# A change to a kernel

A Trainium2 kernel in raw Bass. Each change is traced through the code before it is run; then its result is given, and at the end why.

## The reference

~~~python
import numpy as np
import jax
import jax.numpy as jnp
def _softmax(x, axis=-1):
    return jax.nn.softmax(x, axis=axis)
def _gelu(x):
    return jax.nn.gelu(x, approximate=True)
def _silu(x):
    return jax.nn.silu(x)
def _sigmoid(x):
    return jax.nn.sigmoid(x)
def _layernorm(x, axis=-1, eps=1e-05):
    m = jnp.mean(x, axis=axis, keepdims=True)
    v = jnp.var(x, axis=axis, keepdims=True)
    return (x - m) / jnp.sqrt(v + eps)
def _scatter_add(tgt, idx, src, axis=0):
    return tgt.at[idx].add(src)
def _segment_sum(src, seg, n):
    return jax.ops.segment_sum(src, seg, n)
kernel_name = 'mk_seq_postln_d1_jaxref_r4_e7b352'
def setup_inputs(seed: int=0):
    np.random.seed(seed)
    _w = jnp.asarray
    def _L0_attn_setup():
        import jax, jax.numpy as jnp
        import numpy as np
        import math
        B, T, C = (64, 128, 256)
        LAYER_ID, N_LAYER = (6, 12)
        def _wkv(w, u, k, v):
            b, t, c = k.shape
            def step(carry, kv):
                aa, bb, pp = carry
                kt, vt = kv
                ww = u + kt
                q = jnp.maximum(pp, ww)
                e1 = jnp.exp(pp - q)
                e2 = jnp.exp(ww - q)
                y = (e1 * aa + e2 * vt) / (e1 * bb + e2)
                ww2 = pp + w
                q2 = jnp.maximum(ww2, kt)
                e1 = jnp.exp(ww2 - q2)
                e2 = jnp.exp(kt - q2)
                return ((e1 * aa + e2 * vt, e1 * bb + e2, q2), y)
            init = (jnp.zeros((b, c), k.dtype), jnp.zeros((b, c), k.dtype), jnp.full((b, c), -1e+38, k.dtype))
            _, ys = jax.lax.scan(step, init, (jnp.swapaxes(k, 0, 1), jnp.swapaxes(v, 0, 1)))
            return jnp.swapaxes(ys, 0, 1)
        key = jax.random.key(seed)
        k1, k2, k3, k4, k5 = jax.random.split(key, 5)
        r01 = LAYER_ID / N_LAYER
        r10 = 1.0 - r01
        i = jnp.arange(C, dtype=jnp.float32)
        ddd = i / C
        time_decay = -5.0 + 8.0 * (i / (C - 1)) ** (0.7 + 1.3 * r01)
        zigzag = ((jnp.arange(C) + 1) % 3 - 1).astype(jnp.float32) * 0.5
        time_first = jnp.full((C,), math.log(0.3), jnp.float32) + zigzag
        time_mix_k = (ddd ** r10).reshape(1, 1, C)
        time_mix_v = (ddd ** r10 + 0.3 * r01).reshape(1, 1, C)
        time_mix_r = (ddd ** (0.5 * r10)).reshape(1, 1, C)
        x = jax.random.normal(k1, (B, T, C), jnp.float32)
        Wk = jax.random.normal(k2, (C, C), jnp.float32) * 0.02
        Wv = jax.random.normal(k3, (C, C), jnp.float32) * 0.02
        Wr = jax.random.normal(k4, (C, C), jnp.float32) * 0.02
        Wo = jax.random.normal(k5, (C, C), jnp.float32) * 0.02
        return {'x': x, 'time_decay': time_decay, 'time_first': time_first, 'time_mix_k': time_mix_k, 'time_mix_v': time_mix_v, 'time_mix_r': time_mix_r, 'Wk': Wk, 'Wv': Wv, 'Wr': Wr, 'Wo': Wo}
    _L0_attn_in = _L0_attn_setup()
    def _L0_ffn_setup():
        import jax, jax.numpy as jnp
        import numpy as np
        DIM = 256
        HIDDEN = 768
        SCALE = 1.0 / 127.0
        def _dequant(w_int, dtype):
            return w_int.astype(dtype) * jnp.asarray(SCALE, dtype)
        key = jax.random.key(seed)
        k_x, k_g, k_u, k_d = jax.random.split(key, 4)
        x = jax.random.normal(k_x, (4, 512, DIM), dtype=jnp.float32)
        w_gate = jax.random.randint(k_g, (HIDDEN, DIM), -127, 128, dtype=jnp.int32)
        w_up = jax.random.randint(k_u, (HIDDEN, DIM), -127, 128, dtype=jnp.int32)
        w_down = jax.random.randint(k_d, (DIM, HIDDEN), -127, 128, dtype=jnp.int32)
        return {'x': x, 'w_gate': w_gate, 'w_up': w_up, 'w_down': w_down}
    _L0_ffn_in = _L0_ffn_setup()
    _d = {'L0_attn_x': _L0_attn_in['x'], 'L0_attn_time_decay': _L0_attn_in['time_decay'], 'L0_attn_time_first': _L0_attn_in['time_first'], 'L0_attn_time_mix_k': _L0_attn_in['time_mix_k'], 'L0_attn_time_mix_v': _L0_attn_in['time_mix_v'], 'L0_attn_time_mix_r': _L0_attn_in['time_mix_r'], 'L0_attn_Wk': _L0_attn_in['Wk'], 'L0_attn_Wv': _L0_attn_in['Wv'], 'L0_attn_Wr': _L0_attn_in['Wr'], 'L0_attn_Wo': _L0_attn_in['Wo'], 'L0_ffn_w_gate': _L0_ffn_in['w_gate'], 'L0_ffn_w_up': _L0_ffn_in['w_up'], 'L0_ffn_w_down': _L0_ffn_in['w_down']}
    _x0 = _d['L0_attn_x']
    _d['L0_attn_x'] = jax.random.normal(jax.random.fold_in(jax.random.key(seed), 1), (1, 4096, 256), dtype=_x0.dtype)
    del _x0
    return _d
def reference(L0_attn_x, L0_attn_time_decay, L0_attn_time_first, L0_attn_time_mix_k, L0_attn_time_mix_v, L0_attn_time_mix_r, L0_attn_Wk, L0_attn_Wv, L0_attn_Wr, L0_attn_Wo, L0_ffn_w_gate, L0_ffn_w_up, L0_ffn_w_down):
    def _L0_attn_ref(x, time_decay, time_first, time_mix_k, time_mix_v, time_mix_r, Wk, Wv, Wr, Wo):
        import jax, jax.numpy as jnp
        import numpy as np
        import math
        B, T, C = (64, 128, 256)
        LAYER_ID, N_LAYER = (6, 12)
        def _wkv(w, u, k, v):
            b, t, c = k.shape
            def step(carry, kv):
                aa, bb, pp = carry
                kt, vt = kv
                ww = u + kt
                q = jnp.maximum(pp, ww)
                e1 = jnp.exp(pp - q)
                e2 = jnp.exp(ww - q)
                y = (e1 * aa + e2 * vt) / (e1 * bb + e2)
                ww2 = pp + w
                q2 = jnp.maximum(ww2, kt)
                e1 = jnp.exp(ww2 - q2)
                e2 = jnp.exp(kt - q2)
                return ((e1 * aa + e2 * vt, e1 * bb + e2, q2), y)
            init = (jnp.zeros((b, c), k.dtype), jnp.zeros((b, c), k.dtype), jnp.full((b, c), -1e+38, k.dtype))
            _, ys = jax.lax.scan(step, init, (jnp.swapaxes(k, 0, 1), jnp.swapaxes(v, 0, 1)))
            return jnp.swapaxes(ys, 0, 1)
        xx = jnp.pad(x, ((0, 0), (1, 0), (0, 0)))[:, :-1]
        xk = x * time_mix_k + xx * (1.0 - time_mix_k)
        xv = x * time_mix_v + xx * (1.0 - time_mix_v)
        xr = x * time_mix_r + xx * (1.0 - time_mix_r)
        k = jnp.einsum('btc,dc->btd', xk, Wk)
        v = jnp.einsum('btc,dc->btd', xv, Wv)
        sr = jax.nn.sigmoid(jnp.einsum('btc,dc->btd', xr, Wr))
        w = -jnp.exp(time_decay)
        rwkv = sr * _wkv(w, time_first, k, v)
        return jnp.einsum('btc,dc->btd', rwkv, Wo)
    def _L0_ffn_ref(x, w_gate, w_up, w_down):
        import jax, jax.numpy as jnp
        import numpy as np
        DIM = 256
        HIDDEN = 768
        SCALE = 1.0 / 127.0
        def _dequant(w_int, dtype):
            return w_int.astype(dtype) * jnp.asarray(SCALE, dtype)
        wg = _dequant(w_gate, x.dtype)
        wu = _dequant(w_up, x.dtype)
        wd = _dequant(w_down, x.dtype)
        gate = jnp.einsum('bsd,hd->bsh', x, wg)
        up = jnp.einsum('bsd,hd->bsh', x, wu)
        h = jax.nn.silu(gate) * up
        return jnp.einsum('bsh,dh->bsd', h, wd)
    x = L0_attn_x
    x = _layernorm(x + _L0_attn_ref(x, L0_attn_time_decay, L0_attn_time_first, L0_attn_time_mix_k, L0_attn_time_mix_v, L0_attn_time_mix_r, L0_attn_Wk, L0_attn_Wv, L0_attn_Wr, L0_attn_Wo), axis=-1)
    x = _layernorm(x + _L0_ffn_ref(x, L0_ffn_w_gate, L0_ffn_w_up, L0_ffn_w_down), axis=-1)
    return x
_drawn_inputs = setup_inputs
def setup_inputs(seed=0):
    import zlib
    import numpy as np
    out = dict(_drawn_inputs(seed))
    spreads = {}
    factors = {'L0_attn_time_first': 8.0,
     'L0_attn_time_mix_k': 8.0,
     'L0_attn_time_mix_v': 5.546,
     'L0_attn_time_mix_r': 8.0,
     'L0_attn_Wk': 8.0,
     'L0_attn_Wr': 8.0}
    for name, (base, spread) in spreads.items():
        noise = np.random.default_rng([zlib.crc32(name.encode()), seed]).standard_normal(out[name].shape)
        drawn = base * np.exp(spread * noise) if base else spread * noise
        out[name] = jnp.asarray(drawn.astype(out[name].dtype))
    for name, factor in factors.items():
        out[name] = (out[name] * factor).astype(out[name].dtype)
    return out
~~~

## The kernel

This version passes the check below. Parts that the changes do not touch are left out, as marked.

~~~python
import concourse.bass as bass
from concourse import mybir
from contextlib import ExitStack
def rwkv_swiglu_kernel(nc: bass.Bass, xT: bass.AP, x: bass.AP, params: bass.AP, wk: bass.AP, wv: bass.AP,
                       wr: bass.AP, wo: bass.AP, wg: bass.AP, wu: bass.AP, wd: bass.AP, out: bass.AP):
    f32 = mybir.dt.float32
    f32r = mybir.dt.float32r
    i32 = mybir.dt.int32
    ALU = mybir.AluOpType
    ACT = mybir.ActivationFunctionType
    P = 128
    T, C = x.shape
    H = wd.shape[0]
    N = 512
    NC = T // N + 1
    CH = C // P
    NT = N // P
    NM = H // P
    NP = NM - 2
    NH = 3
    SCALE = 1.0 / 127.0
    EPS = 1e-5
    EXACT = 4096.0
    START = -1e38
    DECAY, FIRST, MIX = 0, 1, 2
    K, V, R = range(3)
    IN_NEW, IN_OLD, OUT_OLD, OUT_NEW = range(4)
    xT_v = xT.rearrange("(h p) t -> p h t", p=P)
    x_v = x.rearrange("(n p) c -> p n c", p=P)
    out_v = out.rearrange("(n p) c -> p n c", p=P)
    ctx = ExitStack()
    with ctx:
        def sb(name, shape, dt=f32):
            return ctx.enter_context(nc.sbuf_tensor(name, shape, dt))
        def ps(name, shape):
            return ctx.enter_context(nc.psum_tensor(name, shape, f32))
        def sem(name):
            return ctx.enter_context(nc.semaphore(name))
        xt = sb("xt", [P, CH, N + 1])
        xt0 = sb("xt0", [P, CH, N // 2 + 1])
        xrow = sb("xrow", [P, NT, C])
        par = sb("par", [P, 5, CH])
        decay = sb("decay", [P, CH])
        neg_decay = sb("neg_decay", [P, CH])
        eps = sb("eps", [P, 1])
        wkT = sb("wkT", [P, CH, C])
        wrT = sb("wrT", [P, CH, C])
        wvT = sb("wvT", [P, CH, C])
        woT = sb("woT", [P, CH, C])
        wg_i = sb("wg_i", [P, CH, H], i32)
        wu_i = sb("wu_i", [P, CH, H], i32)
# ... lines 52 to 64 left out
        ident = sb("ident", [P, P])
        dx = sb("dx", [P, CH, N])
        mix = sb("mix", [P, 3, CH, N])
        pmax = sb("pmax", [P, CH, N + 1])
        state = sb("state", [P, 2, CH, N + 1])
        gap = sb("gap", [P, CH, N])
        wts = sb("wts", [P, 4, CH, N])
        kv = sb("kv", [P, CH, N])
        num = sb("num", [P, CH, N])
        num2 = sb("num2", [P, CH, N])
        den = sb("den", [P, CH, N])
        recv = sb("recv", [P, CH, N])
        rwkv = sb("rwkv", [P, CH, N])
# ... lines 78 to 102 left out
        bank_a = ps("bank_a", [P, 2, N])
        bank_b = ps("bank_b", [P, 2, N])
        bank_c = ps("bank_c", [P, 2, N])
        bank_d = ps("bank_d", [P, 2, N])
# ... lines 107 to 116 left out
        xt0_in = sem("xt0_in")
        xt_in = sem("xt_in")
        xrow_in = sem("xrow_in")
        stored = sem("stored")
        decay_exp = sem("decay_exp")
        decay_ready = sem("decay_ready")
        consts_ready = sem("consts_ready")
        zeros_ready = sem("zeros_ready")
        ident_zero = sem("ident_zero")
        ident_ready = sem("ident_ready")
        state_zero = sem("state_zero")
        wg_ready = sem("wg_ready")
        wu_ready = sem("wu_ready")
# ... lines 130 to 146 left out
        k_ready = sem("k_ready")
# ... lines 148 to 151 left out
        gap_ready = sem("gap_ready")
        args_ready = sem("args_ready")
        wts_ready = sem("wts_ready")
        state_carried = sem("state_carried")
        bb_ready = sem("bb_ready")
        kv_ready = sem("kv_ready")
        aa_ready = sem("aa_ready")
        den_part = sem("den_part")
        den_ready = sem("den_ready")
        num_parts = sem("num_parts")
        num_ready = sem("num_ready")
        ln_ready = sem("ln_ready")
        rec_ready = sem("rec_ready")
        recv_ready = sem("recv_ready")
# ... lines 166 to 195 left out
        def first(c):
            return isinstance(c, int) and c == 0
        def last(c):
            return isinstance(c, int) and c == NC - 1
        def steps(c):
            return N // 2 if isinstance(c, int) and c in (0, NC - 1) else N
        def start(c):
            return 0 if first(c) else c * N - N // 2
        def x1_of(c):
            return x1_last if last(c) else x1
        def gate_bank(c):
            return bank_c if last(c) else bank_a
        def up_bank(c):
            return bank_d if last(c) else bank_b
        def halved(c):
            return N // steps(c)
        def share(c, i, h):
            return CH + 1 if isinstance(c, int) and (c, i, h) == (2, R, 0) else 1
        @block.sync
        def _(sp):
            def rows(c):
                return bass.ds(0 if first(c) else c * NT - NT // 2, steps(c) // P)
            def load_xt(c):
                if not (isinstance(c, int) and c == 1):
                    sp.wait_ge(mixed, (c - 1) * (3 * CH))
                sp.dma_start(xt[:, :, 0:steps(c) + 1],
                             xT_v[:, :, bass.ds(start(c), steps(c) + 1)]).then_inc(xt_in, 16)
            def load_xrow(c):
                if not first(c):
                    sp.wait_ge(res1_ready, c * 2)
                sp.dma_start(xrow[:, 0:steps(c) // P, :],
                             x_v[:, rows(c), :]).then_inc(xrow_in, 16)
            def store(c):
                sp.wait_ge(y_ready, c * NT + NT)
                sp.dma_start(out_v[:, rows(c), :], y[:, 0:steps(c) // P, :]).then_inc(stored, 16)
            def store_half(c, b):
                sp.wait_ge(y_ready, c * NT + 2 * b + 2)
                sp.dma_start(out_v[:, bass.ds(c * NT - NT // 2 + 2 * b, 2), :],
                             y[:, 2 * b:2 * b + 2, :]).then_inc(stored, 16)
            def store_last():
                c = NC - 1
                sp.wait_ge(y_last_ready, steps(c) // P)
                sp.dma_start(out_v[:, rows(c), :], y_last[:, :, :]).then_inc(stored, 16)
            sp.dma_start(xt0[:, :, :], xT_v[:, :, 0:steps(0) + 1]).then_inc(xt0_in, 16)
            sp.dma_start(wkT[:, :, :], wk.rearrange("(h p) d -> p h d", p=P)).then_inc(wk_in, 16)
            load_xt(1)
            sp.dma_start(wg_i[:, :, :], wg.rearrange("(h p) n -> p h n", p=P)).then_inc(wg_in, 16)
            sp.dma_start(wu_i[:, :, :], wu.rearrange("(h p) n -> p h n", p=P)).then_inc(wu_in, 16)
            sp.dma_start(wd_i[:, :, :], wd.rearrange("(m p) c -> p m c", p=P)).then_inc(wd_in, 16)
            sp.dma_start(woT[:, :, :], wo.rearrange("(h p) d -> p h d", p=P)).then_inc(wo_in, 16)
            load_xrow(0)
            load_xt(2)
            load_xrow(1)
            def loads_and_store(c):
                load_xt(c)
                load_xrow(c - 1)
                store(c - 3)
            loads_and_store(3)
            with sp.Fori(4, NC - 1) as c:
                loads_and_store(c)
            loads_and_store(NC - 1)
            load_xrow(NC - 1)
            store(NC - 3)
            store_half(NC - 2, 0)
            store_half(NC - 2, 1)
            store_last()
            sp.wait_ge(stored, 16 * (NC + 1))
        @block.gpsimd
        def _(pool):
            def diff(c, h):
                if h == 0:
                    pool.wait_ge(xt_in, c * 16)
                n = steps(c)
                nc.gpsimd.tensor_tensor(dx[:, h, 0:n], xt[:, h, 1:n + 1], xt[:, h, 0:n],
                                        ALU.subtract).then_inc(dx_ready, 1)
            def mixing(c, i, h):
                pool.wait_ge(dx_scaled, (c - 1) * (3 * CH) + (i * CH + h + 1))
                n = steps(c)
                nc.gpsimd.tensor_tensor(mix[:, i, h, 0:n], mix[:, i, h, 0:n], xt[:, h, 0:n],
                                        ALU.add).then_inc(mixed, share(c, i, h))
            def numerator(c, h):
                pool.wait_ge(num_parts, c * CH + (h + 1))
                n = steps(c)
                nc.gpsimd.tensor_tensor(num[:, h, 0:n], num[:, h, 0:n], num2[:, h, 0:n],
                                        ALU.add).then_inc(num_ready, 1)
            def low_part(c, m):
                pool.wait_ge(hhi_ready, c * NM + (m + 1))
                if not first(c):
                    pool.wait_ge(ffn_ready, c * 2)
                n = steps(c)
                nc.gpsimd.tensor_tensor(hlo[:, m, 0:n], hid[:, m % NH, 0:n], hhi[:, m, 0:n].bitcast(f32),
                                        ALU.subtract).then_inc(hlo_ready, 1)
            def mix_v2():
                pool.wait_ge(dx_scaled, 3 * CH)
                diff(2, 0)
                diff(2, 1)
                pool.wait_ge(v_ready, 2 * CH)
                for h in range(CH):
                    pool.wait_ge(dx_ready, CH + h + 1)
                    nc.gpsimd.tensor_scalar(mix[:, V, h, :], dx[:, h, :], par[:, MIX + V, h:h + 1], None,
                                            ALU.mult).then_inc(v2_scaled, 1)
                    pool.wait_ge(v2_scaled, h + 1)
                    nc.gpsimd.tensor_tensor(mix[:, V, h, :], mix[:, V, h, :], xt[:, h, 0:N],
                                            ALU.add).then_inc(v2_mixed, 1)
            def mix_chunk(c, which=range(3)):
                if not (isinstance(c, int) and c == 2):
                    diff(c, 0)
                    diff(c, 1)
                for i in which:
                    for h in range(CH):
                        mixing(c, i, h)
            def round_(j, ffn, nxt):
# ... lines 308 to 316 left out
                if nxt:
                    mix_chunk(j + 1, (K, R) if isinstance(j, int) and j == 1 else range(3))
            nc.gpsimd.memset(ident[:, :], 0.0).then_inc(ident_zero, 1)
            pool.wait_ge(ident_zero, 1)
            nc.gpsimd.affine_select(out=ident[:, :], in_=ident[:, :], compare_op=ALU.not_equal, fill=1.0, base=0,
                                    pattern=[[-1, P]], channel_multiplier=1).then_inc(ident_ready, 1)
            for h in range(CH):
                pool.wait_ge(r0_scaled, h + 1)
                nc.gpsimd.tensor_tensor(mix0[:, R, h, :], mix0[:, R, h, :], xt0[:, h, 0:steps(0)],
                                        ALU.add).then_inc(r0_mixed, 1)
            mix_chunk(1)
            pool.wait_ge(wd_in, 16)
            nc.gpsimd.tensor_copy(wd_r[:, :, :], wd_i[:, :, :]).then_inc(wd_ready, 1)
            mix_v2()
            pool.wait_ge(wide_ready, 1)
            any_wide = pool.value_load(wide[0:1, 0:1], min_val=0, max_val=1)
            with pool.If(any_wide == 1):
                pool.wait_ge(squares_ready, 6)
                pool.wait_ge(wg_ready, 1)
                pool.wait_ge(wu_ready, 1)
                for w_int, w_f32 in ((wg_i, wg_f), (wu_i, wu_f), (wd_i, wd_f)):
                    nc.gpsimd.tensor_copy(w_f32, w_int[:, :, :]).then_inc(ffn_w_f32_ready, 1)
            round_(1, True, True)
            round_(2, True, True)
            with pool.Fori(3, NC - 2) as j:
                round_(j, True, True)
            round_(NC - 2, True, True)
            round_(NC - 1, True, False)
            for m in range(NP):
                low_part(NC - 1, m)
        @block.scalar
        def _(sc):
            def weight(c, i, h):
                sc.wait_ge(args_ready, c * (4 * CH) + (h * 4 + i + 1))
                old = i in (IN_OLD, OUT_OLD)
                n = steps(c)
                nc.scalar.activation(wts[:, i, h, 0:n], wts[:, i, h, 0:n], ACT.Exp,
                                     scale=-1.0 if old else 1.0).then_inc(wts_ready, 1)
            def scale_dx(c, i, h):
                sc.wait_ge(dx_ready, (c - 1) * CH + (h + 1))
                if not (isinstance(c, int) and c == 1):
                    sc.wait_ge([k_ready, v_ready, r_ready][i], c * CH)
                n = steps(c)
                nc.scalar.activation(mix[:, i, h, 0:n], dx[:, h, 0:n], ACT.Copy,
                                     scale=par[:, MIX + i, h:h + 1]).then_inc(dx_scaled, share(c, i, h))
            def scale_chunk(c, which=range(3)):
                for i in which:
                    for h in range(CH):
                        scale_dx(c, i, h)
            def norm1(c):
# ... lines 367 to 371 left out
                for q in range(steps(c) // P):
                    nc.scalar.activation(x1_of(c)[:, q, :], res1[:, q, :], ACT.Identity, bias=shift1[:, q:q + 1],
                                         scale=rstd1[:, q:q + 1]).then_inc(x1_ready, halved(c))
            def norm2(c, rows):
                if 0 in rows:
# ... lines 377 to 379 left out
                for q in rows:
                    nc.scalar.activation(y[:, q, :], res2[:, q, :], ACT.Identity, bias=shift2[:, q:q + 1],
                                         scale=rstd2[:, q:q + 1]).then_inc(y_ready, halved(c))
            def log_den(c, h):
                sc.wait_ge(den_ready, c * CH + (h + 1))
                n = steps(c)
                nc.scalar.activation(den[:, h, 0:n], den[:, h, 0:n], ACT.Ln, scale=2.0).then_inc(ln_ready, 1)
            def reciprocal(c, h):
                sc.wait_ge(ln_ready, c * CH + (h + 1))
                n = steps(c)
                nc.scalar.activation(den[:, h, 0:n], den[:, h, 0:n], ACT.Exp, scale=-1.0).then_inc(rec_ready, 1)
            def receptance(c, h):
                sc.wait_ge(r_ready, c * CH + (h + 1))
                if not first(c):
                    sc.wait_ge(gated, c * CH)
                n = steps(c)
                nc.scalar.activation(recv[:, h, 0:n], bank_c[:, h, 0:n], ACT.Tanh, scale=0.5).then_inc(recv_ready, 1)
            def rstd(c, mv, lnv, rs, mv_ready, lnv_ready, rstd_ready):
                sc.wait_ge(mv_ready, c * NT + NT)
                nt = steps(c) // P
                nc.scalar.activation(lnv[:, 0:nt], mv[:, 0:nt, 1], ACT.Ln, bias=eps[:, 0:1]).then_inc(lnv_ready, 1)
                sc.wait_ge(lnv_ready, c + 1)
                nc.scalar.activation(rs[:, 0:nt], lnv[:, 0:nt], ACT.Exp, scale=-0.5).then_inc(rstd_ready, 1)
            def x1_high(c, h):
                sc.wait_ge(x1T_ready, c * CH + (h + 1))
                if not first(c):
                    sc.wait_ge(up_ready, c * NM)
                n = steps(c)
                nc.scalar.activation(x1hi[:, h, 0:n], bank_b[:, h, 0:n], ACT.Copy).then_inc(x1hi_ready, 1)
            def silu(c, m):
# ... lines 410 to 413 left out
                nc.scalar.activation(act[:, m % 2, 0:n], gate_bank(c)[:, m % 2, 0:n], ACT.Silu,
                                     scale=SCALE).then_inc(act_ready, 1)
            def hid_high(c, m):
                sc.wait_ge(hid_ready, c * NM + (m + 1))
                if not first(c):
                    sc.wait_ge(ffn_ready, c * 2)
                n = steps(c)
                nc.scalar.activation(hhi[:, m, 0:n], hid[:, m % NH, 0:n], ACT.Copy).then_inc(hhi_ready, 1)
# ... lines 422 to 448 left out
            def first_norm(j, nxt):
                rstd(j, mv1, lnv1, rstd1, mv1_ready, lnv1_ready, rstd1_ready)
                if first(j):
                    nc.scalar.activation(wu_r[:, :, :], wu_i[:, :, :], ACT.Copy).then_inc(wu_ready, 1)
                norm1(j)
                if not first(j) and not last(j):
                    rstd(j - 1, mv2, lnv2, rstd2, mv2_ready, lnv2_ready, rstd2_ready)
                if nxt and not first(j):
                    weights(j + 1, 0, range(2))
                x1_high(j, 0)
                x1_high(j, 1)
                if nxt and not first(j):
                    weights(j + 1, 0, range(2, 4))
                if nxt:
                    weights(j + 1, 1)
            def range_check():
                for n, (w_int, w_in, half) in enumerate(((wg_i, wg_in, 1), (wu_i, wu_in, 1), (wd_i, wd_in, NM // 2))):
                    sc.wait_ge(w_in, 16)
                    for i in range(2):
                        if n + i > 0:
                            sc.wait_ge(squares_ready, 2 * n + i)
                        w_half = w_int[:, i * half:(i + 1) * half, :].rearrange("p a b -> p (a b)")
                        nc.scalar.activation(y[:, :, :].rearrange("p a b -> p (a b)")[:, 0:H], w_half, ACT.Square,
                                             scale=1.0 / EXACT,
                                             accum_out=squares[:, 2 * n + i:2 * n + i + 1]).then_inc(squares_ready, 1)
            def weights(c, h, which=range(4)):
                for i in which:
                    weight(c, i, h)
            nc.scalar.dma_start(par[:, :, :], params).then_inc(par_in, 16)
            nc.scalar.dma_start(wvT[:, :, :], wv.rearrange("(h p) d -> p h d", p=P)).then_inc(wv_in, 16)
            nc.scalar.dma_start(wrT[:, :, :], wr.rearrange("(h p) d -> p h d", p=P)).then_inc(wr_in, 16)
            sc.preload_act_table_set("exp_and_others")
            sc.wait_ge(par_in, 16)
            nc.scalar.activation(decay[:, :], par[:, DECAY, :], ACT.Exp).then_inc(decay_exp, 1)
            for h in range(CH):
                sc.wait_ge(dx0_ready, h + 1)
                nc.scalar.activation(mix0[:, R, h, :], dx0[:, h, :], ACT.Copy,
                                     scale=par[:, MIX + R, h:h + 1]).then_inc(r0_scaled, 1)
            weights(0, 0)
            scale_chunk(1, [K])
# ... lines 489 to 520 left out
        def _(dve):
            def carry_max(c):
                if first(c):
                    return
                n = steps(c - 1)
                nc.vector.tensor_copy(pmax[:, :, 0:1], pmax[:, :, n:n + 1]).then_inc(pmax_carried, 1)
            def running_max(c, h):
                dve.wait_ge(k_ready, c * CH + (h + 1))
                if not first(c):
                    dve.wait_ge(pmax_carried, c)
                n = steps(c)
                nc.vector.tensor_tensor_scan(pmax[:, h, 1:n + 1], neg_decay[:, h:h + 1].broadcast_to([P, n]),
                                             bank_a[:, h, 0:n], pmax[:, h, 0:1], ALU.add,
                                             ALU.max).then_inc(pmax_ready, 1)
            def gaps(c, h):
                dve.wait_ge(pmax_ready, c * CH + (h + 1))
                n = steps(c)
                nc.vector.tensor_tensor(gap[:, h, 0:n], bank_a[:, h, 0:n], pmax[:, h, 0:n],
                                        ALU.subtract).then_inc(gap_ready, 1)
            def exp_args(c, h, which=range(4)):
                dve.wait_ge(gap_ready, c * CH + (h + 1))
                n = steps(c)
                for i in which:
                    s = decay[:, h:h + 1] if i in (IN_NEW, IN_OLD) else par[:, FIRST, h:h + 1]
                    op = ALU.max if i in (IN_OLD, OUT_OLD) else ALU.min
                    nc.vector.tensor_scalar(wts[:, i, h, 0:n], gap[:, h, 0:n], s, 0.0, ALU.add,
                                            op).then_inc(args_ready, 1)
            def weights_there(c, h):
                dve.wait_ge(wts_ready, c * (4 * CH) + (4 * h + 4))
            def carry_state(c):
                if first(c):
                    return
                n = steps(c - 1)
                nc.vector.tensor_copy(state[:, :, :, 0:1], state[:, :, :, n:n + 1]).then_inc(state_carried, 1)
            def scan_bb(c, h):
                weights_there(c, h)
                if not first(c):
                    dve.wait_ge(state_carried, c)
                n = steps(c)
                nc.vector.tensor_tensor_scan(state[:, 1, h, 1:n + 1], wts[:, IN_OLD, h, 0:n], wts[:, IN_NEW, h, 0:n],
                                             state[:, 1, h, 0:1], ALU.mult, ALU.add).then_inc(bb_ready, 1)
            def new_kv(c, h):
                dve.wait_ge(v_ready, c * CH + (h + 1))
                n = steps(c)
                nc.vector.tensor_tensor(kv[:, h, 0:n], wts[:, IN_NEW, h, 0:n], bank_d[:, h, 0:n],
                                        ALU.mult).then_inc(kv_ready, 1)
            def scan_aa(c, h):
                dve.wait_ge(kv_ready, c * CH + (h + 1))
                n = steps(c)
                nc.vector.tensor_tensor_scan(state[:, 0, h, 1:n + 1], wts[:, IN_OLD, h, 0:n], kv[:, h, 0:n],
                                             state[:, 0, h, 0:1], ALU.mult, ALU.add).then_inc(aa_ready, 1)
            def den_old(c, h):
                dve.wait_ge(bb_ready, c * CH + (h + 1))
                if not first(c):
                    dve.wait_ge(rwkv_ready, c * CH)
                n = steps(c)
                nc.vector.tensor_tensor(den[:, h, 0:n], wts[:, OUT_OLD, h, 0:n], state[:, 1, h, 0:n],
                                        ALU.mult).then_inc(den_part, 1)
            def den_sum(c, h):
                dve.wait_ge(den_part, c * CH + (h + 1))
                n = steps(c)
                nc.vector.tensor_tensor(den[:, h, 0:n], den[:, h, 0:n], wts[:, OUT_NEW, h, 0:n],
                                        ALU.add).then_inc(den_ready, 1)
            def num_old(c, h):
                dve.wait_ge(aa_ready, c * CH + (h + 1))
                n = steps(c)
                nc.vector.tensor_tensor(num[:, h, 0:n], wts[:, OUT_OLD, h, 0:n], state[:, 0, h, 0:n], ALU.mult)
            def num_new(c, h):
                n = steps(c)
                nc.vector.tensor_tensor(num2[:, h, 0:n], wts[:, OUT_NEW, h, 0:n], bank_d[:, h, 0:n],
                                        ALU.mult).then_inc(num_parts, 1)
            def numerator(c, h):
                dve.wait_ge(num_parts, c * CH + (h + 1))
                n = steps(c)
                nc.vector.tensor_tensor(num[:, h, 0:n], num[:, h, 0:n], num2[:, h, 0:n],
                                        ALU.add).then_inc(num_ready_dve, 1)
            def gate_num(c, h):
                if first(c):
                    dve.wait_ge(num_ready_dve, h + 1)
                elif last(c):
                    dve.wait_ge(num_ready_dve, CH + h + 1)
                else:
                    dve.wait_ge(num_ready, (c - 1) * CH + (h + 1))
                dve.wait_ge(recv_ready, c * CH + (h + 1))
                n = steps(c)
                nc.vector.scalar_tensor_tensor(out=num[:, h, 0:n], in0=recv[:, h, 0:n], scalar=1.0, in1=num[:, h, 0:n],
                                               op0=ALU.add, op1=ALU.mult).then_inc(gated, 1)
            def divide(c, h):
                dve.wait_ge(gated, c * CH + (h + 1))
# ... lines 610 to 613 left out
                nc.vector.tensor_tensor(rwkv[:, h, 0:n], num[:, h, 0:n], den[:, h, 0:n],
                                        ALU.mult).then_inc(rwkv_ready, 1)
            def row_stats(c, res, stats, res_ready, stats_ready, tiles=None):
                for q in tiles or range(steps(c) // P):
                    if q % 2 == 0:
                        dve.wait_ge(res_ready, c * 2 + halved(c) * (q // 2 + 1))
                    nc.vector.bn_stats(stats[:, q, :], res[:, q, :]).then_inc(stats_ready, halved(c))
            def mean_var(c, stats, mv, mv_ready):
                for q in range(steps(c) // P):
                    nc.vector.bn_aggr(mv[:, q, :], stats[:, q, :]).then_inc(mv_ready, halved(c))
            def residual1_stats(c):
# ... lines 625 to 627 left out
                for b in range(2 // halved(c)):
                    dve.wait_ge(attn_ready, c * 2 + halved(c) * (b + 1))
                    nc.vector.tensor_tensor(res1[:, 2 * b:2 * b + 2, :], attn[:, 2 * b:2 * b + 2, :],
                                            xrow[:, 2 * b:2 * b + 2, :], ALU.add).then_inc(res1_ready, halved(c))
                    row_stats(c, res1, stats1, res1_ready, stats1_ready, (2 * b, 2 * b + 1))
            def norm_rows(c, out, res, mv, rs, rstd_ready, ready, count):
                dve.wait_ge(rstd_ready, c + 1)
                for q in range(steps(c) // P):
                    nc.vector.tensor_scalar(out[:, q, :], res[:, q, :], mv[:, q, 0:1], rs[:, q:q + 1],
                                            ALU.subtract, ALU.mult).then_inc(ready, count)
            def shift_rows1(c):
                dve.wait_ge(rstd1_ready, c + 1)
                nt = steps(c) // P
                nc.vector.scalar_tensor_tensor(out=shift1[:, 0:nt], in0=mv1[:, 0:nt, 0], scalar=-1.0, in1=rstd1[:, 0:nt],
                                               op0=ALU.mult, op1=ALU.mult).then_inc(shift1_ready, 1)
            def x1_low(c, h):
                dve.wait_ge(x1hi_ready, c * CH + (h + 1))
                if not first(c):
                    dve.wait_ge(up_ready, c * NM)
                n = steps(c)
                nc.vector.tensor_tensor(x1lo[:, h, 0:n], bank_b[:, h, 0:n], x1hi[:, h, 0:n].bitcast(f32),
                                        ALU.subtract).then_inc(x1lo_ready, 1)
            def product(c, m):
# ... lines 651 to 657 left out
                nc.vector.tensor_tensor(hid[:, m % NH, 0:n], up_bank(c)[:, m % 2, 0:n], act[:, m % 2, 0:n],
                                        ALU.mult).then_inc(hid_ready, 1)
            def low_part(c, m):
                dve.wait_ge(hhi_ready, c * NM + (m + 1))
                if not first(c):
                    dve.wait_ge(ffn_ready, c * 2)
                n = steps(c)
                nc.vector.tensor_tensor(hlo[:, m, 0:n], hid[:, m % NH, 0:n], hhi[:, m, 0:n].bitcast(f32),
                                        ALU.subtract).then_inc(hlo_last_ready, 1)
            def residual2(c, banks=range(2)):
                if not first(c) and not last(c):
                    dve.wait_ge(y_ready, c * NT)
                for b in banks:
                    dve.wait_ge(ffn_ready, c * 2 + halved(c) * (b + 1))
                    nc.vector.scalar_tensor_tensor(out=(res2_last if last(c) else res2)[:, 2 * b:2 * b + 2, :], in0=ffn[:, 2 * b:2 * b + 2, :],
                                                   scalar=SCALE * SCALE, in1=x1_of(c)[:, 2 * b:2 * b + 2, :],
                                                   op0=ALU.mult, op1=ALU.add).then_inc(res2_ready, halved(c))
            def shift_rows2(c):
                dve.wait_ge(rstd2_ready, c + 1)
                nt = steps(c) // P
                nc.vector.scalar_tensor_tensor(out=shift2[:, 0:nt], in0=mv2[:, 0:nt, 0], scalar=-1.0, in1=rstd2[:, 0:nt],
                                               op0=ALU.mult, op1=ALU.mult).then_inc(shift2_ready, 1)
            def round_(j, ffn, nxt):
                def hidden(m):
                    if ffn:
                        product(j - 1, m)
                if not (isinstance(j, int) and j == 1):
                    begin_recurrence(j)
                scan_bb(j, 1)
                new_kv(j, 1)
                scan_aa(j, 0)
                hidden(0)
                scan_aa(j, 1)
                hidden(1)
                den_old(j, 0)
                den_old(j, 1)
                hidden(2)
                num_old(j, 0)
                num_old(j, 1)
                hidden(3)
                num_new(j, 0)
                num_new(j, 1)
                hidden(4)
                den_sum(j, 0)
                den_sum(j, 1)
                if first(j) or last(j):
                    numerator(j, 0)
                    numerator(j, 1)
                if last(j):
                    gate_num(j, 0)
                    gate_num(j, 1)
                    hidden(5)
# ... lines 710 to 730 left out
                    return
                if first(j):
                    next_max(1)
                    exp_args(1, 0)
                    norm_stats1(0)
                    range_flag()
                    exp_args(1, 1, [0, 1])
                    wide_flag()
                    exp_args(1, 1, [2])
                    norm_rows(0, x1, res1, mv1, rstd1, rstd1_ready, x1_ready, halved(0))
                    exp_args(1, 1, [3])
                    x1_low(0, 0)
                    x1_low(0, 1)
                    begin_recurrence(1)
                    return
                residual2(j - 1, range(2 // halved(j - 1)))
                row_stats(j - 1, res2, stats2, res2_ready, stats2_ready)
# ... lines 748 to 754 left out
                shift_rows1(j)
                running_max(j + 1, 1)
                gaps(j + 1, 0)
                gaps(j + 1, 1)
                exp_args(j + 1, 0)
                shift_rows2(j - 1)
                exp_args(j + 1, 1, (IN_NEW, IN_OLD))
                x1_low(j, 0)
                x1_low(j, 1)
                exp_args(j + 1, 1, (OUT_OLD, OUT_NEW))
            def range_flag():
                dve.wait_ge(squares_ready, 6)
                nc.vector.tensor_reduce(squares_max[:, :], squares[:, :], mybir.AxisListType.X,
                                        ALU.max).then_inc(squares_max_ready, 1)
                dve.wait_ge(squares_max_ready, 1)
                nc.vector.tensor_scalar(out_of_range[:, :], squares_max[:, :], 1.0, None,
                                        ALU.is_gt).then_inc(out_of_range_ready, 1)
            def wide_flag():
                dve.wait_ge(out_of_range_total, 1)
                nc.vector.tensor_scalar(wide[:, :], bank_b[0:1, 1, 0:1], 1.0, None, ALU.min).then_inc(wide_ready, 1)
            def begin_recurrence(c):
                carry_state(c)
                scan_bb(c, 0)
                new_kv(c, 0)
            def next_max(c):
                carry_max(c)
                running_max(c, 0)
                running_max(c, 1)
                gaps(c, 0)
                gaps(c, 1)
            def norm_stats1(c):
                residual1_stats(c)
                dve.wait_ge(stats1_ready, c * NT + NT)
                mean_var(c, stats1, mv1, mv1_ready)
            nc.vector.memset(eps[:, :], EPS)
            nc.vector.memset(zeros[:, :], 0.0).then_inc(zeros_ready, 1)
            nc.vector.memset(ones[:, :], 1.0)
            nc.vector.memset(pmax[:, :, 0:1], START)
            nc.vector.memset(state[:, :, :, 0:1], 0.0).then_inc(consts_ready, 1)
            def mix0_step(i, h):
                dve.wait_ge(dx0_ready, h + 1)
                nc.vector.scalar_tensor_tensor(out=mix0[:, i, h, :], in0=dx0[:, h, :],
                                               scalar=par[:, MIX + i, h:h + 1], in1=xt0[:, h, 0:steps(0)],
                                               op0=ALU.mult, op1=ALU.add).then_inc(kv0_mixed, 1)
            dve.wait_ge(xt0_in, 16)
            for h in range(CH):
# ... lines 801 to 803 left out
                    dve.wait_ge(par_in, 16)
                mix0_step(K, h)
            mix0_step(V, 0)
            mix0_step(V, 1)
            dve.wait_ge(decay_exp, 1)
            nc.vector.tensor_scalar(neg_decay[:, :], decay[:, :], -1.0, None, ALU.mult).then_inc(decay_ready, 1)
            dve.wait_ge(consts_ready, 1)
            dve.wait_ge(decay_ready, 1)
            for h in range(CH):
                running_max(0, h)
                gaps(0, h)
                exp_args(0, h)
            round_(0, False, True)
            round_(1, True, True)
            round_(2, True, True)
            with dve.Fori(3, NC - 2) as j:
# ... lines 820 to 838 left out
            def keep_warm(bank, times):
                for _ in range(times):
                    nc.tensor.matmul(bank[:, 0, 0:C], zeros[:, 0:P], zeros[:, :], start=True, stop=True)
# ... lines 842 to 1003 left out
def kernel(**inputs):
# ... lines 1005 to 1022 left out
    args = [nc.dram_tensor(k, v.shape, mybir.dt.from_np(v.dtype), kind="ExternalInput").ap()
            for k, v in arrays.items()]
    out = nc.dram_tensor("out", x.shape, mybir.dt.float32, kind="ExternalOutput").ap()
# ... lines 1026 to 1029 left out
~~~

## The check

Each version is built for the chip and then run in the instruction-level simulator with its race detector on. The run must end, and the outputs must be finite and agree with the reference within bounds. A version can fail by a data race, a semaphore race, a deadlock, NaN or inf, wrong values, a read of memory that it has not written, or a refusal by the build. The simulator fills memory that was never written with NaN and refuses most reads of bytes that still belong to an earlier tile.

## Change 1, to the kernel above

~~~diff
--- before.py
+++ after.py
@@ -24,7 +24,9 @@
     START = -1e38
     DECAY, FIRST, MIX = 0, 1, 2
     K, V, R = range(3)
-    IN_NEW, IN_OLD, OUT_OLD, OUT_NEW = range(4)
+    IN_NEW, IN_OLD, OUT = range(3)
+    NW = 3
+    CAP = 30.0
     xT_v = xT.rearrange("(h p) t -> p h t", p=P)
     x_v = x.rearrange("(n p) c -> p n c", p=P)
     out_v = out.rearrange("(n p) c -> p n c", p=P)
@@ -68,7 +70,7 @@
         pmax = sb("pmax", [P, CH, N + 1])
         state = sb("state", [P, 2, CH, N + 1])
         gap = sb("gap", [P, CH, N])
-        wts = sb("wts", [P, 4, CH, N])
+        wts = sb("wts", [P, NW, CH, N])
         kv = sb("kv", [P, CH, N])
         num = sb("num", [P, CH, N])
         num2 = sb("num2", [P, CH, N])
@@ -156,7 +158,6 @@
         bb_ready = sem("bb_ready")
         kv_ready = sem("kv_ready")
         aa_ready = sem("aa_ready")
-        den_part = sem("den_part")
         den_ready = sem("den_ready")
         num_parts = sem("num_parts")
         num_ready = sem("num_ready")
@@ -274,9 +275,10 @@
                 nc.gpsimd.tensor_tensor(mix[:, i, h, 0:n], mix[:, i, h, 0:n], xt[:, h, 0:n],
                                         ALU.add).then_inc(mixed, share(c, i, h))
             def numerator(c, h):
+                pool.wait_ge(aa_ready, c * CH + (h + 1))
                 pool.wait_ge(num_parts, c * CH + (h + 1))
                 n = steps(c)
-                nc.gpsimd.tensor_tensor(num[:, h, 0:n], num[:, h, 0:n], num2[:, h, 0:n],
+                nc.gpsimd.tensor_tensor(num[:, h, 0:n], num2[:, h, 0:n], state[:, 0, h, 0:n],
                                         ALU.add).then_inc(num_ready, 1)
             def low_part(c, m):
                 pool.wait_ge(hhi_ready, c * NM + (m + 1))
@@ -347,11 +349,10 @@
         @block.scalar
         def _(sc):
             def weight(c, i, h):
-                sc.wait_ge(args_ready, c * (4 * CH) + (h * 4 + i + 1))
-                old = i in (IN_OLD, OUT_OLD)
+                sc.wait_ge(args_ready, c * (NW * CH) + (h * NW + i + 1))
                 n = steps(c)
                 nc.scalar.activation(wts[:, i, h, 0:n], wts[:, i, h, 0:n], ACT.Exp,
-                                     scale=-1.0 if old else 1.0).then_inc(wts_ready, 1)
+                                     scale=-1.0 if i == IN_OLD else 1.0).then_inc(wts_ready, 1)
             def scale_dx(c, i, h):
                 sc.wait_ge(dx_ready, (c - 1) * CH + (h + 1))
                 if not (isinstance(c, int) and c == 1):
@@ -458,7 +459,7 @@
                 x1_high(j, 0)
                 x1_high(j, 1)
                 if nxt and not first(j):
-                    weights(j + 1, 0, range(2, 4))
+                    weights(j + 1, 0, [OUT])
                 if nxt:
                     weights(j + 1, 1)
             def range_check():
@@ -471,7 +472,7 @@
                         nc.scalar.activation(y[:, :, :].rearrange("p a b -> p (a b)")[:, 0:H], w_half, ACT.Square,
                                              scale=1.0 / EXACT,
                                              accum_out=squares[:, 2 * n + i:2 * n + i + 1]).then_inc(squares_ready, 1)
-            def weights(c, h, which=range(4)):
+            def weights(c, h, which=range(NW)):
                 for i in which:
                     weight(c, i, h)
             nc.scalar.dma_start(par[:, :, :], params).then_inc(par_in, 16)
@@ -537,16 +538,15 @@
                 n = steps(c)
                 nc.vector.tensor_tensor(gap[:, h, 0:n], bank_a[:, h, 0:n], pmax[:, h, 0:n],
                                         ALU.subtract).then_inc(gap_ready, 1)
-            def exp_args(c, h, which=range(4)):
+            def exp_args(c, h, which=range(NW)):
                 dve.wait_ge(gap_ready, c * CH + (h + 1))
                 n = steps(c)
                 for i in which:
-                    s = decay[:, h:h + 1] if i in (IN_NEW, IN_OLD) else par[:, FIRST, h:h + 1]
-                    op = ALU.max if i in (IN_OLD, OUT_OLD) else ALU.min
-                    nc.vector.tensor_scalar(wts[:, i, h, 0:n], gap[:, h, 0:n], s, 0.0, ALU.add,
-                                            op).then_inc(args_ready, 1)
+                    s = par[:, FIRST, h:h + 1] if i == OUT else decay[:, h:h + 1]
+                    nc.vector.tensor_scalar(wts[:, i, h, 0:n], gap[:, h, 0:n], s, CAP if i == OUT else 0.0, ALU.add,
+                                            ALU.max if i == IN_OLD else ALU.min).then_inc(args_ready, 1)
             def weights_there(c, h):
-                dve.wait_ge(wts_ready, c * (4 * CH) + (4 * h + 4))
+                dve.wait_ge(wts_ready, c * (NW * CH) + (NW * h + NW))
             def carry_state(c):
                 if first(c):
                     return
@@ -569,30 +569,22 @@
                 n = steps(c)
                 nc.vector.tensor_tensor_scan(state[:, 0, h, 1:n + 1], wts[:, IN_OLD, h, 0:n], kv[:, h, 0:n],
                                              state[:, 0, h, 0:1], ALU.mult, ALU.add).then_inc(aa_ready, 1)
-            def den_old(c, h):
+            def den_sum(c, h):
                 dve.wait_ge(bb_ready, c * CH + (h + 1))
                 if not first(c):
                     dve.wait_ge(rwkv_ready, c * CH)
                 n = steps(c)
-                nc.vector.tensor_tensor(den[:, h, 0:n], wts[:, OUT_OLD, h, 0:n], state[:, 1, h, 0:n],
-                                        ALU.mult).then_inc(den_part, 1)
-            def den_sum(c, h):
-                dve.wait_ge(den_part, c * CH + (h + 1))
-                n = steps(c)
-                nc.vector.tensor_tensor(den[:, h, 0:n], den[:, h, 0:n], wts[:, OUT_NEW, h, 0:n],
+                nc.vector.tensor_tensor(den[:, h, 0:n], wts[:, OUT, h, 0:n], state[:, 1, h, 0:n],
                                         ALU.add).then_inc(den_ready, 1)
-            def num_old(c, h):
-                dve.wait_ge(aa_ready, c * CH + (h + 1))
-                n = steps(c)
-                nc.vector.tensor_tensor(num[:, h, 0:n], wts[:, OUT_OLD, h, 0:n], state[:, 0, h, 0:n], ALU.mult)
             def num_new(c, h):
                 n = steps(c)
-                nc.vector.tensor_tensor(num2[:, h, 0:n], wts[:, OUT_NEW, h, 0:n], bank_d[:, h, 0:n],
+                nc.vector.tensor_tensor(num2[:, h, 0:n], wts[:, OUT, h, 0:n], bank_d[:, h, 0:n],
                                         ALU.mult).then_inc(num_parts, 1)
             def numerator(c, h):
                 dve.wait_ge(num_parts, c * CH + (h + 1))
-                n = steps(c)
-                nc.vector.tensor_tensor(num[:, h, 0:n], num[:, h, 0:n], num2[:, h, 0:n],
+                dve.wait_ge(aa_ready, c * CH + (h + 1))
+                n = steps(c)
+                nc.vector.tensor_tensor(num[:, h, 0:n], num2[:, h, 0:n], state[:, 0, h, 0:n],
                                         ALU.add).then_inc(num_ready_dve, 1)
             def gate_num(c, h):
                 if first(c):
@@ -685,21 +677,17 @@
                     begin_recurrence(j)
                 scan_bb(j, 1)
                 new_kv(j, 1)
+                hidden(0)
                 scan_aa(j, 0)
-                hidden(0)
+                hidden(1)
                 scan_aa(j, 1)
-                hidden(1)
-                den_old(j, 0)
-                den_old(j, 1)
                 hidden(2)
-                num_old(j, 0)
-                num_old(j, 1)
-                hidden(3)
                 num_new(j, 0)
                 num_new(j, 1)
-                hidden(4)
+                hidden(3)
                 den_sum(j, 0)
                 den_sum(j, 1)
+                hidden(4)
                 if first(j) or last(j):
                     numerator(j, 0)
                     numerator(j, 1)
@@ -734,11 +722,10 @@
                     exp_args(1, 0)
                     norm_stats1(0)
                     range_flag()
-                    exp_args(1, 1, [0, 1])
+                    exp_args(1, 1, [IN_NEW, IN_OLD])
                     wide_flag()
-                    exp_args(1, 1, [2])
                     norm_rows(0, x1, res1, mv1, rstd1, rstd1_ready, x1_ready, halved(0))
-                    exp_args(1, 1, [3])
+                    exp_args(1, 1, [OUT])
                     x1_low(0, 0)
                     x1_low(0, 1)
                     begin_recurrence(1)
@@ -761,7 +748,7 @@
                 exp_args(j + 1, 1, (IN_NEW, IN_OLD))
                 x1_low(j, 0)
                 x1_low(j, 1)
-                exp_args(j + 1, 1, (OUT_OLD, OUT_NEW))
+                exp_args(j + 1, 1, [OUT])
             def range_flag():
                 dve.wait_ge(squares_ready, 6)
                 nc.vector.tensor_reduce(squares_max[:, :], squares[:, :], mybir.AxisListType.X,
~~~

### Trace

1. Hunks in order.
- Constants: `IN_NEW, IN_OLD, OUT = range(3)`, `NW = 3` and `CAP = 30.0` replace four weight indices.
- `wts` shrinks to `[P, NW, CH, N]`. The semaphore `den_part` goes.
- Pool `numerator`: adds a wait on `aa_ready`, reads `num2` and `state[:, 0, h, 0:n]`, and is now the first writer of `num`.
- Scalar `weight`: counts per `NW`, scale -1 only for `IN_OLD`. `first_norm` issues `[OUT]`. The `weights` default becomes `range(NW)`.
- Vector `exp_args`: three arguments, `OUT` capped at 30. `weights_there` uses a new count.
- `den_old` and `num_old` go. `den_sum` takes over the `bb_ready` and `rwkv_ready` waits. `num_new` reads `OUT`. The Vector `numerator` reads `state`.
- Vector `round_`: `hidden` calls, `scan_aa`, `num_new` and `den_sum` change places. Two lists of `exp_args` change.

2. Is the algebra still the reference's? The reference gives (e1·aa + e2·v)/(e1·bb + e2). Dividing both parts by e1 gives (aa + r·v)/(bb + r), with r = exp(u + k - pp). `gap` is `bank_a - pmax` over columns 0:n, hence k minus the old maximum, and `par[:, FIRST]` adds u. `den_sum` adds `OUT` and `state[:, 1, h, 0:n]`. `num_new` forms r·v and `numerator` adds `state[:, 0, h, 0:n]`. The formulas agree.

3. Can r overflow, or the cap spoil a value? At t=0, pmax is -1e38 and gap is about 1e38. `ALU.min` with 30 makes r about 1.07e13, aa = bb = 0, and the quotient is v. Later one of the two input weights is always 1, so bb stays at least 1 and at most about 4096. Wherever the true exponent exceeds 30, the old part weighs at most about 4096/1e13, below fp32 rounding. A very negative exponent gives r = 0 and leaves aa/bb, as the reference does. No zero denominator appears.

4. Does the reciprocal survive? `log_den` takes Ln of 2·den, at most about 2.1e13, so about 30.7, and `reciprocal` takes Exp of its negative, about 5e-14. An fp32 rounding at 30.7 costs about 2e-6 relative. The product with `num` of order 1e13·v returns to order v. The Trainium skill gives exp a budget of 400 ULP, and states no domain limit for Ln that 2e13 would pass. Values stay finite and close.

5. Are signs right in `weight`? `IN_OLD` stores max(gap+decay, 0) and is scaled by -1. `IN_NEW` stores a min and keeps +1. `OUT` stores a min with 30 and keeps +1. Each exponent has the needed sign.

6. Counts of `args_ready`. Chunk 0: `exp_args(0, 0)` raises it to 3, `exp_args(0, 1)` to 6. `weight(0, 2, 1)` waits for 0 + 3 + 2 + 1 = 6. Chunk 1: `exp_args(1, 0)` reaches 9, `[IN_NEW, IN_OLD]` reaches 11, `[OUT]` reaches 12. `weight(1, 2, 1)` waits 6 + 6 = 12. A middle chunk, c=4: base 24, half 0 reaches 27, the pair 29, `OUT` 30, in index order. The last, c=8, starts at 48 and ends at 54. Every wait names its own argument.

7. `wts_ready`: `weights_there(c, h)` waits 6c + 3h + 3; for c=1, h=0 that is 9, which is all three exponentials of half 0. `scan_bb` makes this wait before `new_kv`, `num_new` and `den_sum`, so `OUT` is exponentiated before use. The scalar side issues `range(2)`, `[OUT]`, then half 1, the same order. The call for chunk 1 half 0 lies in a left-out part and is unchanged.

8. Who writes `num` before `gate_num`? In chunks 0 and 8, the Vector `numerator` writes it and increments `num_ready_dve`. In chunks 1 to 7 Pool writes it and increments `num_ready`, and `gate_num` waits (c-1)·2 + h + 1. Reads of `num2` follow `num_parts`. Is aa complete? `aa_ready` at 2c + h + 1 counts `scan_aa(c, h)`, incremented once per half per chunk. No read precedes its writer.

9. Can Pool overwrite `num` of chunk c while Vector's `divide(c-1)` still reads it? Formerly Vector wrote it first in `num_old`. Pool now waits `num_parts` from `num_new(c, h)`, which stands on the Vector queue after `divide(c-1)`. The Trainium skill gives VectorE a strict FIFO, but in-order issue alone is not completion. A chain of waits also shows the completion. `round_(c-1)` ends with `shift_rows1(c-1)`, which waits for `rstd1_ready`. That follows `mean_var(c-1)`, whose rows need `attn_ready`, and attention needs rwkv of c-1, produced by `divide`. For c=1, `norm_stats1(0)` and `norm_rows(0, ...)` give the same chain. The attention body is left out, but its product depends on `rwkv` by data. The overwrite is ordered.

10. Can Vector overwrite `state` while Pool reads it? `carry_state(c+1)` writes column 0 and `scan_aa(c+1)` columns 1:n+1. `gate_num(c, h)` waits for Pool's `num_ready`, `divide(c)` waits for `gated`, and by step 9 round c cannot end without rwkv. `begin_recurrence(c+1)` opens the next round. Even the column-0 write comes after Pool's read. In chunks 0 and 8 Vector itself reads `state`; `begin_recurrence(1)` follows `norm_rows(0, ...)`, past rwkv of chunk 0.

11. Does Pool see column 0 as carried? `scan_bb(c, h)` waits `state_carried` at c, and `scan_aa` follows behind `kv_ready`. `aa_ready` therefore lies after the carry; for chunk 0 a memset supplies zero.

12. `num2` reuse: `num_new(c+1)` writes after `gate_num(c)` has waited for the reading sum. `den`: `den_sum` keeps `rwkv_ready` at 2c, so the earlier divide is done, and waits `bb_ready` for its input. `wts` is refilled only after chunk c's `den_sum`, whose completion feeds the log, the divide and rwkv. The removed waits leave no hole.

13. Deadlock by the new order? `hidden(0)` now precedes `scan_aa(j, 0)`, and `hidden(1)` precedes `scan_aa(j, 1)`. The only foreign consumer of aa is Pool's `numerator`, which needs `num_parts` too. Formerly `num_parts` came after `hidden(3)`; now after `hidden(2)`. `den_ready` came after `hidden(4)`; now after `hidden(3)`. `hid` has three slots, so `product` 3 may need low part 0 and `product` 4 low part 1. Pool's and Scalar's recurrence inputs arrive no later relative to those products than before. The left-out Pool order cannot gain a cycle from an earlier signal.

14. Legality: Pool's operands are all SBUF fp32 with n columns and 128 partitions. `den_sum` has two SBUF inputs starting at partition 0. `bank_d` is the only PSUM input of `num_new`, and `num_parts` still marks its final reader. The immediate 30 beside a pointer scalar has the form of the previous 0.0. Space shrinks.

15. Left-out parts could name a removed constant, but no printed line does. The riskiest access is Pool's read of `state`, closed by `gate_num`'s wait on `num_ready` before the next `carry_state`. The forecast is a pass, the remaining risk being in unprinted lines and Ln at large arguments.

Verdict before the run: it passes the check (chance of passing: 87 in 100).

### Result

The version passed the check. It also gave the right result on a Trainium2 chip.

## Why change 1 passed

A near version produced NaN or inf:

~~~text
NonfiniteError: dt.float32@gap_set:[[1024, 128], [1, 256]]_acted has 127 nonfinite elements, 0.3875732421875%
~~~

From that version to this one (the hunks that bear on the fault; 10 others are left out):

~~~diff
--- before.py
+++ after.py
@@ -22,9 +22,10 @@
     EPS = 1e-5
     EXACT = 4096.0
+    START = -1e38
     DECAY, FIRST, MIX = 0, 1, 2
     K, V, R = range(3)
     IN_NEW, IN_OLD, OUT = range(3)
     NW = 3
-    CAP = 2.0 ** 44
+    CAP = 30.0
     xT_v = xT.rearrange("(h p) t -> p h t", p=P)
     x_v = x.rearrange("(n p) c -> p n c", p=P)
@@ -351,11 +349,6 @@
         @block.scalar
         def _(sc):
-            def weight_out(c, h):
-                sc.wait_ge(gap_ready, c * CH + (h + 1))
-                n = steps(c)
-                nc.scalar.activation(wts[:, OUT, h, 0:n], gap[:, h, 0:n], ACT.Exp,
-                                     bias=par[:, FIRST, h:h + 1]).then_inc(wts_ready, 1)
-            def weight_in(c, i, h):
-                sc.wait_ge(args_ready, c * (2 * CH) + (h * 2 + i + 1))
+            def weight(c, i, h):
+                sc.wait_ge(args_ready, c * (NW * CH) + (h * NW + i + 1))
                 n = steps(c)
                 nc.scalar.activation(wts[:, i, h, 0:n], wts[:, i, h, 0:n], ACT.Exp,
@@ -554,9 +539,10 @@
                 nc.vector.tensor_tensor(gap[:, h, 0:n], bank_a[:, h, 0:n], pmax[:, h, 0:n],
                                         ALU.subtract).then_inc(gap_ready, 1)
-            def exp_args(c, h):
+            def exp_args(c, h, which=range(NW)):
                 dve.wait_ge(gap_ready, c * CH + (h + 1))
                 n = steps(c)
-                for i in (IN_NEW, IN_OLD):
-                    nc.vector.tensor_scalar(wts[:, i, h, 0:n], gap[:, h, 0:n], decay[:, h:h + 1], 0.0, ALU.add,
+                for i in which:
+                    s = par[:, FIRST, h:h + 1] if i == OUT else decay[:, h:h + 1]
+                    nc.vector.tensor_scalar(wts[:, i, h, 0:n], gap[:, h, 0:n], s, CAP if i == OUT else 0.0, ALU.add,
                                             ALU.max if i == IN_OLD else ALU.min).then_inc(args_ready, 1)
             def weights_there(c, h):
@@ -589,10 +575,10 @@
                     dve.wait_ge(rwkv_ready, c * CH)
                 n = steps(c)
-                nc.vector.scalar_tensor_tensor(out=den[:, h, 0:n], in0=wts[:, OUT, h, 0:n], scalar=CAP,
-                                               in1=state[:, 1, h, 0:n], op0=ALU.min, op1=ALU.add).then_inc(den_ready, 1)
+                nc.vector.tensor_tensor(den[:, h, 0:n], wts[:, OUT, h, 0:n], state[:, 1, h, 0:n],
+                                        ALU.add).then_inc(den_ready, 1)
             def num_new(c, h):
                 n = steps(c)
-                nc.vector.scalar_tensor_tensor(out=num2[:, h, 0:n], in0=wts[:, OUT, h, 0:n], scalar=CAP,
-                                               in1=bank_d[:, h, 0:n], op0=ALU.min, op1=ALU.mult).then_inc(num_parts, 1)
+                nc.vector.tensor_tensor(num2[:, h, 0:n], wts[:, OUT, h, 0:n], bank_d[:, h, 0:n],
+                                        ALU.mult).then_inc(num_parts, 1)
             def numerator(c, h):
                 dve.wait_ge(num_parts, c * CH + (h + 1))
~~~

The easy place to break is the merged weight exp(u + k - pmax). The old pair clamped both exponents at 0; `OUT` has no such ceiling, and with `memset(pmax[:, :, 0:1], START)` its argument is about 1e38 at the first step. The line that keeps it finite is `CAP if i == OUT else 0.0` with `ALU.min`: the argument is capped at 30 before `ACT.Exp`, so the weight stays near 1.07e13.

The near version capped the result instead. `weight_out` ran `ACT.Exp` straight on `gap[:, h, 0:n]` with `bias=par[:, FIRST, h:h + 1]`, and `CAP = 2.0 ** 44` was applied afterwards in `den_sum` and `num_new` by `op0=ALU.min`. How it began the maximum is not printed, but it had no `START`, and a gap of 1e38 in the first column would alone have made 128 nonfinite values, one per row, against the 127 reported. The likely source of the large arguments is a new key far above the old maximum, which passes fp32's exp range, about 88.7. The message names an activation over gap, 128 rows of 256 columns; 127 of 32768 is 0.38757 percent, as printed. The 256 columns fit chunk 0, likely, or the last one. The min would bring inf back to a finite value, but the check refuses a nonfinite value on the way. The rule comes from the message; whether the chip's final output would stay right is not run.

The trace in hindsight. The forecast was right. Step 3 decided it: it follows the 1e38 gap through `ALU.min` with 30 to 1.07e13, and the near run supports it. Recounted: 4096/1.07e13 is about 3.8e-10, below fp32 rounding; ln(2.14e13) is about 30.7; the waits 6, 12, 9, 30 and 54 hold.

Step 9 is false in "ends with `shift_rows1(c-1)`": after it stand `running_max`, `gaps`, `exp_args`, `shift_rows2` and `x1_low`, and `exp_args(j + 1, 1, [OUT])` is last. Its wait on `rstd1_ready` still precedes the next round, so the ordering stands.

Steps 8, 9, 10, 12 and 13 lean partly on left-out bodies, among them attention, `divide`, `product` and the Pool `round_`. The result settles those doubts for the check, and the correct chip run supports the Ln range of step 4.

To carry over. When a softmax-style recurrence is rescaled so that one exponential loses its ceiling of 0, check that the cap stands on the argument before the exponential; a min on its result leaves an inf on the way, which this check refuses.
